# A change to a kernel

A Trainium2 kernel in raw Bass. Each change is traced through the code before it is run; then its result is given, and at the end why.

## The inputs

The reference program's inputs, by name, type and shape:

~~~text
x: float32 [6250, 96]
src: int32 [100000]
dst: int32 [100000]
edge_attr_4: float32 [100000, 4]
L0_gnn_W: float32 [96, 96]
L0_gnn_b: float32 [96]
L1_gnn_W_node: float32 [96, 96]
L1_gnn_b_node: float32 [96]
L1_gnn_g_node: float32 [96]
L1_gnn_beta_node: float32 [96]
L1_gnn_W_edge: float32 [4, 96]
L1_gnn_b_edge: float32 [96]
L1_gnn_g_edge: float32 [96]
L1_gnn_beta_edge: float32 [96]
L1_gnn_W_msg: float32 [288, 96]
L1_gnn_b_msg: float32 [96]
L1_gnn_g_msg: float32 [96]
L1_gnn_beta_msg: float32 [96]
L2_gnn_Wl1: float32 [96, 96]
L2_gnn_bl1: float32 [96]
L2_gnn_Wr1: float32 [96, 96]
L2_gnn_Wl2: float32 [96, 96]
L2_gnn_bl2: float32 [96]
L2_gnn_Wr2: float32 [96, 96]
L3_gnn_W1l: float32 [96, 96]
L3_gnn_b1: float32 [96]
L3_gnn_W1r: float32 [96, 96]
L3_gnn_W2l: float32 [96, 96]
L3_gnn_b2: float32 [96]
L3_gnn_W2r: float32 [96, 96]
~~~

## The kernel

This version passes the check below. Parts that the changes do not touch are left out, as marked.

~~~python
import math
from contextlib import ExitStack
import numpy as np
import concourse.bass as bass
from concourse import mybir
P = 128
F = 96
# ... lines 8 to 13 stand in the diff
MSG_EPS = 1e-7
EPS = 1e-5
BIG = 1e38
HC = 8
PARTS = 3
AK = PARTS * PARTS * EDGE_DIM
SLOTS = 4
PACK = 4
REPEAT = 1024
NOW = 2
BATCH = 8
MATRICES = ["W0", "W_node", "W_src", "W_dst", "W_ef"]
BIAS = {"W0": 0}
CONVS = 4
COLUMNS = ["b_node", "g_node", "beta_node", "b_edge", "g_edge", "beta_edge", "b_msg", "g_msg", "beta_msg"]
SOFT, MESSAGE = range(2)
PASSES = [SOFT, MESSAGE]
def joints(n_edges):
    return math.ceil(edge_tiles(n_edges) / P)
def edge_tiles(n_edges):
    return RING * math.ceil(n_edges / (TE * RING))
def node_tiles(n_nodes):
    return GT * math.ceil(n_nodes / (P * GT))
def wait(eng, semaphore, value):
    if not (isinstance(value, int) and value <= 0):
        eng.wait_ge(semaphore, value)
class Chain:
    def __init__(self, eng, semaphore):
        self.eng, self.semaphore, self.base, self.n = eng, semaphore, 0, 0
# ... lines 43 to 46 left out
def build(nc, n_edges, x_in, chunk_last_in, node_rows_in, dst_cols_in, dst_before_in, dst_seq_in, src_cols_in, node_cols_in, next_row_in,
# ... lines 48 to 54 left out
    ET = edge_tiles(n_edges)
    EI = ET // RING
    EP = ET * TE
    NT = node_tiles(n_nodes)
    NG = NT // GT
# ... lines 60 to 64 left out
    CB = math.ceil(CN / P)
    assert CN <= P * HC
    EXT = joints(n_edges)
    KB = NT + EXT
    JOBS = EXT + NT
    assert n_nodes < NP and EXT == 2 and TE <= 2048 and JOBS == 51 and SLOTS == 4
    PARTS_F = PARTS * F
    PACKS = math.ceil(NT / PACK)
    SCATTERS = math.ceil(n_edges / P)
    EARLY = ET * NOW
    LATE = CN - EARLY
    BATCHES = math.ceil((SCATTERS - EARLY) / BATCH)
    assert LATE > 0 and SCATTERS > EARLY
    FIRST_ROUNDS = 7
    ROWS_DONE = [1 + math.ceil((min((i + 1) * P * CH, SCATTERS) - EARLY) / BATCH) for i in range(EXT)]
    assert ROWS_DONE[-1] == BATCHES + 1
    ctx = ExitStack()
    with ctx:
        def sb(name, shape, t=f32):
            return ctx.enter_context(nc.sbuf_tensor(name, shape, t))
        def dram(name, shape, t=f32):
            return nc.dram_tensor(name, shape, t, kind="Internal").ap()
        def sem(name):
            return ctx.enter_context(nc.semaphore(name))
        def ring_sems(name):
            return [sem(f"{name}{s}") for s in range(RING)]
        def sems(suffix, names):
            return {n: sem(f"{n}_{suffix}") for n in names.split()}
# ... lines 93 to 98 left out
        CELLS = JOBS * P * KB * P
        adj_all = dram("adj", [CELLS + (RING * NOW + LATE) * P, 1], f16)
        adj = adj_all[0:CELLS, :].rearrange("(t p c) a -> t p (c a)", p=P, c=KB * P)
# ... lines 102 to 106 left out
        soft_sums_t = soft_sums.rearrange("(t p c) f -> t p (c f)", p=P, c=CH)
        sums_t = sums.rearrange("(t p c) f -> t p (c f)", p=P, c=CH)
        flag_t = flag_dram.rearrange("(t e) -> t e", e=2 * TE)
        caps_t = caps_dram[1:EP + 1].rearrange("(t e) -> t e", e=2 * TE)
        def node_rows(table, g):
            return table.rearrange("(k p) f -> p k f", p=P)[:, bass.ds(g * GT, GT), :]
        gather_table = [relu_table, src_table]
        ident = sb("ident", [P, P])
        ones = sb("ones", [P, P])
        W = {n: sb(f"m_{n}", [F, F]) for n in MATRICES if n not in BIAS}
        W.update({n: sb(f"m_{n}", [F + 1, F]) for n in BIAS})
        col = {n: sb(f"c_{n}", [F, 1]) for n in COLUMNS}
        w_edge = sb("w_edge", [AK, F])
        w_edge_parts = sb("w_edge_parts", [AK, F], bf16)
        w_ef_scaled = sb("w_ef_scaled", [F, F])
        x_sb = sb("x_sb", [P, NT, F])
        hidden = sb("hidden", [P, NP])
        h_sb = hidden[:, 0:NT * F].rearrange("p (k f) -> p k f", f=F)
        node_feat = hidden[0:F, :]
        z_sb = hidden[:, 0:NT * F].rearrange("p (k f) -> p k f", f=F)
        end_row = sb("end_row", [P, NT], i32)
        dst_row = sb("dst_row", [P, NT], i32)
        first_rank = sb("first_rank", [1, CN], i32)
# ... lines 130 to 136 stand in the diff
            used = [0]
            def part(parts, width):
                used[0] += width
                assert used[0] <= tensor.shape[1], (used[0], tensor.shape)
                return tensor[0:parts, used[0] - width:used[0]]
# ... lines 142 to 148 stand in the diff
        out_ring = sb("out_ring", [P, RING, CH, 2 * F])
        ranks = sb("ranks", [P, RING, TE], i8)
        flags = sb("flags", [F, RING, TE], i8)
        attr = sb("attr", [AK, RING, TE], bf16)
        dump = sb("dump", [F, GC])
        relu_dump = sb("relu_dump", [F, TE])
        second = sb("second", [P, 7680])
        early = sb("early", [P, KB * PARTS_F // 2])
        parts_of_y = [t[:, 0:KB * PARTS_F // 2].bitcast(bf16).rearrange("p (b c f) -> p b c f", c=PARTS, f=F)
                      for t in (early, second)]
        soft = parts_of(second)
        last_max = soft(F, 1 + RING * TE)
        caps = soft(F, RING * TE // 2).bitcast(bf16).rearrange("p (s e) -> p s e", s=RING)
        weight = soft(F, 2 * TE).rearrange("p (b e) -> p b e", b=2)
        weighted = soft(F, 2 * TE).rearrange("p (b e) -> p b e", b=2)
        message = parts_of(second)
        h_ring = message(F, 2 * TE).rearrange("p (b e) -> p b e", b=2)
        rank_hot = message(P, 2 * TE).rearrange("p (b e) -> p b e", b=2)
        keys = message(P, RING * TE).rearrange("p (b e) -> p b e", b=RING)
        same = message(P, CH * TE // 2).bitcast(bf16).rearrange("p (c e) -> p c e", c=CH)
        nodes = parts_of(second)
        grp, xg, res, sq, ng, dg = [nodes(P, GT * F).rearrange("p (k f) -> p k f", f=F) for _ in range(6)]
        fa, fx = nodes(F + 1, GC), nodes(F, GC)
        first = parts_of(area)
        seq_now, seq_before, seq_int = [first(P, SEQ).bitcast(i32) for _ in range(3)]
# ... lines 174 to 180 left out
        shared = KB * PARTS_F // 2 - CN
        src_cols = early[:, shared:].bitcast(i32)
        setup = parts_of(early[:, 0:shared])
        zeros = setup(P, KB * P // 4).bitcast(f16)
# ... lines 185 to 188 left out
        is_in = setup(P, GT * P).rearrange("p (k e) -> p k e", e=P)
        search_rows = [t.bitcast(i32).rearrange("p (k e) -> p k e", e=P) for t in (
            out_ring.rearrange("p s c f -> p (s c f)")[:, 0:HALF_GROUPS * GC],
            area[:, NT * 2 * F:NT * 2 * F + (NG - HALF_GROUPS) * GC])]
# ... lines 193 to 198 left out
        cells(P, KB * P // 4)
# ... lines 200 to 202 left out
        next_row, next_cols = sb("next_row", [P, ET], i32), sb("next_cols", [P, EXT], i32)
        joint_row, joint_block = sb("joint_row", [P, ET]), sb("joint_block", [P, EXT])
        joint_low, joint_tile = sb("joint_low", [P, EXT], i32), sb("joint_tile", [P, EXT], i32)
        joint_at, joint_cell = sb("joint_at", [P, EXT]), sb("joint_cell", [P, EXT], i32)
        tail = parts_of(area)
# ... lines 208 to 217 left out
        links = area[:, 2 * KB * P // 2:2 * KB * P // 2 + NT * EXT * P // 2].bitcast(f16)\
# ... lines 219 to 222 left out
        weigh = sb("weigh", [P, TE + (CH - 1) * P], bf16)
        early_cols = slice(0, (CH - 1) * P)
        own_cols = slice((CH - 1) * P, CH * P)
# ... lines 226 to 234 left out
        ef_sum, ef_sq = sb("ef_sum", [F, ET]), sb("ef_sq", [F, ET])
        mg_sum, mg_sq = sb("mg_sum", [F, ET]), sb("mg_sq", [F, ET])
        nd_sum, nd_sq = sb("nd_sum", [F, NG]), sb("nd_sq", [F, NG])
# ... lines 238 to 245 left out
        mean, rstd = sb("mean", [P, GT]), sb("rstd", [P, GT])
# ... lines 247 to 258 left out
        ps = ctx.enter_context(nc.psum_tensor("ps", [P, 8, 512], f32))
        def bank(b, parts=P, width=512):
            return ps[0:parts, b, 0:width]
        def projected_pack(b):
            return ps[:, 4 + 2 * b:6 + 2 * b, :].rearrange("p b (k n) -> p (b k) n", n=2 * P)
        DECAY_BANK = 4
        ROW_NUMBERS, WEIGHTS_BANK = 4, 5
        weigh_words = bank(WEIGHTS_BANK, P, (TE + (CH - 1) * P) // 2)
        weigh_ps = weigh_words.bitcast(bf16)
        def node_major(b):
            return ps[:, b:b + 2, :].rearrange("p b (k n) -> p (b k) n", n=P)
        def feature_major(b):
            return ps[0:F, b:b + 2, :].rearrange("p b n -> p (b n)")[:, 0:GC]
        weights_landed, x_landed = sem("weights_landed"), sem("x_landed")
        cols_landed, seq_landed = sem("cols_landed"), sem("seq_landed")
        pool_step, consts_made = sem("pool_step"), sem("consts_made")
        dve_step = sem("dve_step")
        flag_made = sem("flag_made")
        attr_in_landed, w_split = sem("attr_in_landed"), sem("w_split")
        attr_cast, attr_left = sem("attr_cast"), sem("attr_left")
        soft_stored, later_stored = sem("soft_stored"), sem("later_stored")
        WEIGHTS = len(MATRICES) + len(BIAS) + CONVS + len(COLUMNS)
        SOFT_STORES, LATER_STORES = 3 + 2 * PARTS, 2 + CB
        ranks_summed, ranks_made = sem("ranks_summed"), sem("ranks_made")
        starts_made = sem("starts_made")
# ... lines 284 to 290 stand in the diff
        coefs_made, ef_bias_summed = sem("coefs_made"), sem("ef_bias_summed")
        diags_made, rows_spread = sem("diags_made"), sem("rows_spread")
        idx_landed = sem("idx_landed")
# ... lines 294 to 300 stand in the diff
        ends_ready = sem("ends_ready")
        var_summed, rooted = sem("var_summed"), sem("rooted")
        coef_var_made, coef_rooted = sem("coef_var_made"), sem("coef_rooted")
        EDGE = "turned summed back copied"
        edge = [sems(f"e{p}", EDGE + {SOFT: " hid hrelu squared maxed scored parted expd weighed wrapped",
                                      MESSAGE: " hid hrelu squared relued placed counted"}[kind])
                for p, kind in enumerate(PASSES)]
        node = [sems(f"n{p}", "copied mixed normed kept taken"
                     + {SOFT: " prepared turned turned2 copied2 src_made src_kept dst_made dst_kept dst_stored stored nh_made"
                              " nh_kept nh_squared"}.get(kind, ""))
                for p, kind in enumerate(PASSES)]
        cells_in_landed, cells_made, joint_cells_made = sem("cells_in_landed"), sem("cells_made"), sem("joint_cells_made")
        keys_turned, keys_kept, keys_stored = sem("keys_turned"), sem("keys_kept"), sem("keys_stored")
        keys_landed = [sem(f"keys_landed{h}") for h in range(RING // 2)]
        zeros_made, adj_cleared, marked, redirected, joint_ones_made = (
            sem("zeros_made"), sem("adj_cleared"), sem("marked"), sem("redirected"), sem("joint_ones_made"))
        adj_made = [sem(f"adj_made{s}") for s in range(RING)]
        constants_kept = sem("constants_kept")
        late_redirected = sem("late_redirected")
        late_made, adj_ready = [sem(f"late_made{b}") for b in range(2)], sem("adj_ready")
        joint_landed, links_landed, linked = sem("joint_landed"), sem("links_landed"), sem("linked")
        held = sem("held")
        elsewhere_made = sem("elsewhere_made")
        slot_landed = [sem(f"slot_landed{s}") for s in range(SLOTS)]
        out_landed = [sem(f"out_landed{b}") for b in range(2)]
        conv = sems("conv", "summed_up reduced extended posted turned evicted projected zkept split kept centred rooted"
# ... lines 327 to 335 left out
        def over_tiles(eng, lead, lag=None):
            lead(0, 0)
            for u in range(EI):
                for s in range(RING):
                    if u * RING + s + 1 < ET:
# ... lines 341 to 353 left out
        def over_groups(eng, lead, lag, last=None, chain=None, steps=0, late=False):
# ... lines 355 to 359 left out
            with eng.Fori(1, NG - 1) as g:
# ... lines 361 to 369 left out
            if chain:
                chain.base, chain.n = start + steps * (NG - 1), 0
            lag(NG - 1)
            last(NG - 2)
            last(NG - 1)
# ... lines 375 to 377 left out
        def over_jobs(step, eng, chain=None, steps=0, jobs=JOBS, head=EXT + 1 + SLOTS):
            tail = jobs - SLOTS
            for j in range(head):
                step(j, j % SLOTS, j // SLOTS)
            start = chain.base + chain.n if chain else 0
            rounds = (tail - head) // SLOTS
            assert head + rounds * SLOTS == tail
            with eng.Fori(0, rounds) as u:
                if chain:
                    chain.base, chain.n = u * (SLOTS * steps) + start, 0
                for i in range(SLOTS):
                    step(u * SLOTS + (head + i), (head + i) % SLOTS, u + (head + i) // SLOTS)
                assert not chain or chain.n == SLOTS * steps, chain.n
            if chain:
                chain.base, chain.n = start + rounds * SLOTS * steps, 0
            for j in range(tail, jobs):
                step(j, j % SLOTS, j // SLOTS)
        def over_first_jobs(step, eng, between):
            head, tail = SLOTS + 1, NT - SLOTS
            for j in range(head):
                step(j, j % SLOTS, j // SLOTS)
            middle = head + FIRST_ROUNDS * SLOTS
            for at, rounds in ((head, FIRST_ROUNDS), (middle, (tail - middle) // SLOTS)):
                with eng.Fori(0, rounds) as u:
                    for i in range(at, at + SLOTS):
                        step(u * SLOTS + i, i % SLOTS, u + i // SLOTS)
                if at == head:
                    between()
            assert (tail - middle) % SLOTS == 0
            for j in range(tail, NT):
                step(j, j % SLOTS, j // SLOTS)
        def jobs_in_front(q):
            return NT + JOBS * (q - 1)
        def uses_of_slot(lane, q):
            return len(range(lane, NT, SLOTS)) + len(range(lane, JOBS, SLOTS)) * (q - 1) if q else 0
        def wait_for_tables(eng, p):
            if PASSES[p] == MESSAGE:
                eng.wait_ge(node[p - 1]["stored"], 16 * NG)
                eng.wait_ge(node[p - 1]["dst_stored"], 16 * NT)
        def norms_before(p):
            return NG * p
# ... lines 419 to 422 left out
        def _(sp):
# ... lines 424 to 462 left out
            for p, kind in enumerate(PASSES):
# ... lines 464 to 466 left out
                def load(u, h):
                    s = 2 * h
                    use, t, pair = p * EI + u, u * RING + s, u * (RING // 2) + h
                    one = bass.ds(pair, 1)
                    if kind == MESSAGE:
                        _, firsts = nc.values_load_multi_w_load_instructions(
                            first_rank[0:1, bass.ds(t * CH, 2 * CH)], engines=[mybir.EngineType.SP], min_val=0, max_val=NP,
                            skip_runtime_bounds_check_because="a count of runs, of which there are NP at most")
# ... lines 475 to 487 left out
                    else:
# ... lines 489 to 491 left out
                        wait(sp, e["turned"], t + 2 - RING)
                        sp.dma_start(ranks[:, s:s + 2, :].rearrange("p s e -> p (s e)"),
                                     ranks_t[one, :].to_broadcast([P, 2 * TE])).then_inc(ranks_landed[h], 16)
                        for c in range(2 * CH):
                            sp.dma_start(dst_rows[:, s + c // CH, c % CH, :], dst_table[bass.ds(firsts[c], P), :])\
                              .then_inc(window_landed[s + c // CH], 16)
# ... lines 498 to 501 left out
                if kind == SOFT:
                    for tile in range(EI, JOBS):
# ... lines 504 to 508 left out
                for u in range(1, EI):
# ... lines 510 to 522 left out
            sp.wait_ge(node[-1]["kept"], NG)
            def fill_first(j, lane, nth):
                if not (isinstance(j, int) and j < SLOTS):
                    sp.wait_ge(conv["summed_up"], j - (SLOTS - 1))
# ... lines 527 to 539 left out
            sp.dma_start(links, adj[0:NT, :, NT * P:KB * P].rearrange("t p (e n) -> p t e n", e=EXT)).then_inc(links_landed, 16)
            for q in range(1, CONVS):
                def fill(j, lane, nth):
                    if isinstance(j, int) and j < SLOTS:
                        if q > 1:
                            sp.wait_ge(conv["summed_up"], jobs_in_front(q) - (JOBS - 1 - lane) % SLOTS)
                        elif lane < EXT:
                            sp.wait_ge(conv["summed_up"], NT - (NT - 1 - lane) % SLOTS)
                        else:
                            sp.wait_ge(linked, EXT + NT)
                    else:
                        sp.wait_ge(conv["summed_up"], j + (jobs_in_front(q) - SLOTS + 1))
                    joint = isinstance(j, int) and j < EXT
                    at = NT + j if joint else j - EXT
                    width = NT if joint else KB
                    tile = adj[at, :, 0:width * P] if isinstance(at, int) else \
                        adj[bass.ds(at, 1), :, :].rearrange("a p c -> (a p) c")
# ... lines 557 to 561 left out
        def _(pool):
# ... lines 563 to 574 left out
            nc.gpsimd.memset(ident[:, :], 0.0)
# ... lines 576 to 580 left out
            nc.gpsimd.affine_select(out=ident[:, :], in_=ident[:, :], compare_op=ALU.not_equal, fill=1.0, base=0,
                                    pattern=[[-1, P]], channel_multiplier=1)
            nc.gpsimd.affine_select(out=shift, in_=shift, compare_op=ALU.not_equal, fill=1.0, base=1,
                                    pattern=[[-1, P]], channel_multiplier=1)
            chain.do(nc.gpsimd.affine_select(out=tri_bf[:, :], in_=tri_bf[:, :], compare_op=ALU.is_ge, fill=0.0, base=0,
                                             pattern=[[1, P]], channel_multiplier=-1))
            nc.gpsimd.affine_select(out=shift, in_=shift, compare_op=ALU.not_equal, fill=1.0, base=1 - P,
                                    pattern=[[-1, P]], channel_multiplier=1)
            nc.gpsimd.memset(tri_bf[0:1, :], 0.0).then_inc(consts_made, 1)
            nc.gpsimd.memset(zeros, 0.0).then_inc(zeros_made, 1)
            nc.gpsimd.memset(one_h[:, :], 1.0)
            nc.gpsimd.memset(weigh[:, early_cols], float(REPEAT))
            chain.do(nc.gpsimd.memset(weigh[:, CH * P - P:], 1.0))
            nc.gpsimd.affine_select(out=weigh[:, own_cols], in_=weigh[:, own_cols], compare_op=ALU.is_ge, fill=float(REPEAT),
                                    base=0, pattern=[[1, P]], channel_multiplier=-1)
            iota(iota_p[:, :], [[0, 1]], 1)
            nc.gpsimd.iota(elsewhere[:, :, :], pattern=[[P * NOW, RING], [P, NOW]], base=CELLS, channel_multiplier=1)
            nc.gpsimd.iota(joint_row[:, :], pattern=[[1, ET]], base=NP, channel_multiplier=0,
                           allow_small_or_imprecise_dtypes=True)
            nc.gpsimd.iota(joint_block[:, :], pattern=[[1, EXT]], base=NT, channel_multiplier=0,
                           allow_small_or_imprecise_dtypes=True).then_inc(consts_made, 1)
            pool.wait_ge(chunk_found, 1)
            for k in range(NT):
                g = k // GT
# ... lines 605 to 623 stand in the diff
                    for c in range(NOW):
                        pool.indirect_dma_start(
                            out=adj_all, out_offset=bass.IndirectOffsetOnAxis(ap=cell_ring[:, s, c:c + 1], axis=0),
                            in_=copies_ring[:, s, c:c + 1], in_offset=None).then_inc(adj_made[s], 16)
                if kind == SOFT:
                    pool.wait_ge(idx_landed, 16)
                    for t in range(ET):
                        gather(t)
                else:
                    pool.wait_ge(adj_cleared, 16 * 2 * JOBS)
                    for t in range(ET + 2):
                        if t < ET:
                            gather(t)
                        if t >= 3:
                            scatter(t - 3)
                    scatter(ET - 1)
                    pool.wait_ge(joint_cells_made, 1)
                    for i in range(EXT):
                        pool.indirect_dma_start(
                            out=adj_all, out_offset=bass.IndirectOffsetOnAxis(ap=joint_cell[:, i:i + 1], axis=0),
                            in_=one_h[:, :], in_offset=None).then_inc(joint_ones_made, 16)
                def ends_of(g):
                    groups = p * len(range(g % 2, NG, 2)) + g // 2 + 1
                    pool.wait_ge(ends_landed[g % 2], 16 * GT * groups)
                    pool.sem_inc(ends_ready, 1)
                pool.wait_ge(index_made, 1)
                for s in range(RING):
                    pool.wait_ge(sums_stored[s], 16 * EI * (p + 1))
                for g in range(NG):
                    for k in range(g * GT, (g + 1) * GT):
                        wide = 2 * F if kind == SOFT else F
                        pool.indirect_dma_start(out=ends[:, k, 0:wide], out_offset=None,
# ... lines 656 to 660 left out
                ends_of(NG - 1)
                if kind == MESSAGE:
# ... lines 663 to 667 left out
                    for s in range(RING):
                        pool.wait_ge(adj_made[s], 16 * NOW * EI)
                    pool.wait_ge(joint_ones_made, 16 * EXT)
                    pool.sem_inc(adj_ready, 1)
                    for i in range(BATCHES):
                        for c in range(i * BATCH, min((i + 1) * BATCH, SCATTERS - EARLY)):
                            pool.indirect_dma_start(
                                out=adj_all, out_offset=bass.IndirectOffsetOnAxis(ap=cell_late[:, c:c + 1], axis=0),
# ... lines 676 to 679 left out
                if kind == SOFT:
# ... lines 681 to 683 left out
                    for g in range(NG):
                        pool.wait_ge(n["dst_kept"], g + 1)
                        for k in range(GT):
                            at = dst_row[:, g * GT + k:g * GT + k + 1]
                            pool.indirect_dma_start(out=dst_table, out_offset=bass.IndirectOffsetOnAxis(ap=at, axis=0),
                                                    in_=dg[:, k, :], in_offset=None).then_inc(n["dst_stored"], 16)
        @block.tensor
        def _(pe):
# ... lines 692 to 700 left out
            for b in range(CB):
                m = min(P, CN - b * P)
                nc.tensor.matmul(ps[0:m, 4 + b // 4, (b % 4) * P:(b % 4 + 1) * P], starts[:, b * P:b * P + m], tri_bf[:, :],
                                 start=True, stop=True)
            for h in range(2):
                last = nc.tensor.matmul(bank(2 + h, 1, CN // 2), ones_bf[:, :], starts[:, h * CN // 2:(h + 1) * CN // 2],
                                        start=True, stop=True)
            last.then_inc(ranks_summed, 1)
            pe.wait_ge(summed_up_to, 1)
            nc.tensor.matmul(bank(7, P, NT), shift, up_to, start=True, stop=True).then_inc(shifted, 1)
            pe.wait_ge(deg_made, 1)
            pe.wait_ge(ranks_made, 1)
            nc.tensor.matmul(bank(3, P, NT), tri[:, :], has[:, :], start=True, stop=True)
            nc.tensor.matmul(bank(4, P, NT), ones[:, :], has[:, :], start=True, stop=True).then_inc(prefix_summed, 1)
            pe.wait_ge(soft_stored, 16 * SOFT_STORES)
            pe.wait_ge(weights_landed, 16 * WEIGHTS)
            for p, kind in enumerate(PASSES):
                e, n = edge[p], node[p]
                def project(u, s):
                    t = u * RING + s
                    wait(pe, attr_landed[s // 2], (p * EI + u + 1) * 16)
                    wait(pe, e["hrelu"], t - 1)
                    nc.tensor.matmul(bank(6 + s % 2, F), w_edge_parts[:, :], attr[:, s, :], start=True, stop=True)\
# ... lines 724 to 733 stand in the diff
                    wait(pe, e["hrelu"], t + 1)
# ... lines 735 to 746 stand in the diff
                def turn_back(u, s):
                    t = u * RING + s
                    wait(pe, e["summed"], t + 1)
                    wait(pe, e["copied"], t if kind == SOFT else t - 1)
                    for r, b in ((sum_ring, 2), (num_ring, 3)) if kind == SOFT else ((sum_ring, 2 + s % 2),):
                        for c in range(CH):
                            last = nc.tensor.transpose(ps[:, b, c * F:(c + 1) * F],
                                                       r[:, (s * CH + c) * P:(s * CH + c + 1) * P], ident[0:F, 0:F])
                    last.then_inc(e["back"], 1)
                def turn_and_project(u, s):
                    turn(u, s)
                    project(u, s)
                def score_and_turn_back(u, s):
                    score(u, s)
                    tile_before(turn_back, u, s)
                if kind == SOFT:
                    over_tiles(pe, turn_and_project, lambda u, s: two_before(turn_back, u, s))
                    for s in (RING - 2, RING - 1):
                        turn_back(EI - 1, s)
                elif kind == MESSAGE:
                    pe.wait_ge(coefs_made, 1)
                    nc.tensor.matmul(bank(2, F, 1), W["W_ef"][:, :], t_ef[:, :], start=True, stop=True)\
                      .then_inc(ef_bias_summed, 1)
                    over_tiles(pe, project, score_and_turn_back)
                    turn_back(EI - 1, RING - 1)
                    pe.wait_ge(e["counted"], ET)
                    pe.wait_ge(diags_made, 1)
                    pe.wait_ge(e["copied"], ET)
# ... lines 775 to 777 left out
                if kind == SOFT:
                    pe.wait_ge(cells_made, 1)
                    pe.wait_ge(e["hrelu"], ET)
                    for b in range(CB):
                        m = min(P, CN - b * P)
                        last = nc.tensor.transpose(ps[0:m, 6 + b // 4, (b % 4) * P:(b % 4 + 1) * P],
                                                   key[:, b * P:b * P + m].bitcast(f32), ident[:, :])
# ... lines 785 to 787 left out
                def turn_nodes(g):
# ... lines 789 to 791 left out
                    for k in range(GT):
                        last = nc.tensor.transpose(feature_major(0)[:, k * P:(k + 1) * P], grp[:, k, :], ident[:, :])
                    last.then_inc(n["turned"], 1)
                def mix(g):
                    pe.wait_ge(n["copied"], g + 1)
                    wait(pe, taken, g)
                    for k in range(GT):
# ... lines 799 to 801 left out
                def project_nodes(g):
                    pe.wait_ge(n["normed"], g + 1)
                    wait(pe, n["copied2"], g)
                    for k in range(GT):
                        last = nc.tensor.transpose(feature_major(2)[:, k * P:(k + 1) * P], ng[:, k, :], ident[:, :])
# ... lines 807 to 809 left out
                    for k in range(GT):
# ... lines 811 to 818 left out
                    for k in range(GT):
# ... lines 820 to 822 left out
                def turn_features(g):
                    pe.wait_ge(n["copied"], g + 1)
                    wait(pe, taken, g)
                    for k in range(GT):
                        last = nc.tensor.transpose(node_major(4)[:, k, 0:F], fx[:, k * P:(k + 1) * P], ident[0:F, 0:F])
# ... lines 828 to 832 left out
            def turn_into(q, k, b, source):
                wait(pe, conv["evicted"], two_back(q * NT, k))
                nc.tensor.transpose(bank(2 + b, F, P), source, ident[:, :]).then_inc(conv["turned"], 1)
# ... lines 836 to 841 left out
            def turn_pack(q, g, source_of):
                wait(pe, conv["evicted"], two_packs_back(q * NT, g))
                for k in pack_tiles(g):
                    at = k % PACK * P
                    last = nc.tensor.transpose(bank(2 + g % 2, F)[:, at:at + P], source_of(k), ident[:, :])
                last.then_inc(conv["turned"], len(pack_tiles(g)))
            def project_pack(q, g):
# ... lines 849 to 851 left out
                for k in pack_tiles(g):
                    at = k % PACK * P
                    last = nc.tensor.matmul(projected_pack(g % 2)[:, k % PACK, 0:2 * F], turned_pack[:, g % 2, at:at + P],
# ... lines 855 to 862 left out
            for g in range(PACKS + 1):
                if g < PACKS:
                    pe.wait_ge(node[-1]["kept"], (pack_end(0, g) - 1) // GT + 1)
# ... lines 866 to 891 left out
            def link_pack(g):
                wait(pe, conv["posted"], two_packs_back(0, g))
                for k in pack_tiles(g):
                    at = k % PACK * F
                    for e in range(EXT):
                        for c in range(PARTS):
                            last = nc.tensor.matmul(bank(g % 2)[:, at:at + F], links[:, k, e, :], y[:, NT + e, c, :],
# ... lines 899 to 908 left out
            for q in range(1, CONVS):
                y = parts_of_y[q % 2]
                turn_at, project_at = (28, 38) if q % 2 else (12, 26)
                def sum_up(j, lane, nth):
# ... lines 913 to 922 left out
                    for s in range(NT if joint else KB):
# ... lines 924 to 934 left out
                        last = nc.tensor.matmul(bank(b, P, PARTS_F), slots[:, lane, s, :],
                                                y[:, s, :, :].rearrange("p c f -> p (c f)"), start=s == 0,
                                                stop=s == (NT if joint else KB) - 1)
# ... lines 938 to 940 left out
        def _(act):
# ... lines 942 to 953 left out
            act.dma_start(next_row[:, :], next_row_in.to_broadcast([P, ET])).then_inc(cells_in_landed, 16)
# ... lines 955 to 960 left out
            for p, kind in enumerate(PASSES):
# ... lines 962 to 978 left out
                def copy_back(u, s):
                    use, t = p * EI + u, u * RING + s
                    wait(act, e["back"], t + 1)
                    wait(act, sums_stored[s], use * 16)
                    if kind == SOFT:
                        for half, b in ((0, 2), (1, 3)):
                            last = nc.scalar.activation(out_ring[:, s, :, half * F:(half + 1) * F],
                                                        bank(b, P, CH * F).rearrange("p (c f) -> p c f", f=F), ACT.Copy)
# ... lines 987 to 990 left out
                    else:
                        o = out_ring[:, s, 0:CH // 2, :].rearrange("p c f -> p (c f)")
                        nc.scalar.activation(o, bank(2 + s % 2, P, CH * F), ACT.Copy).then_inc(e["copied"], 1)
# ... lines 994 to 1008 left out
                def relu_features(u, s):
                    t = u * RING + s
                    wait(act, e["hid"], t + 1)
                    wait(act, e["turned"], t - 1)
                    nc.scalar.activation(h_ring[:, s % 2, :], bank(6 + s % 2, F), ACT.Relu, bias=col["b_edge"][:, :])\
                      .then_inc(e["hrelu"], 1)
                def relu_message(u, s):
                    t = u * RING + s
                    wait(act, e["turned"], t + 1)
# ... lines 1018 to 1020 left out
                if kind == SOFT:
                    over_tiles(act, soften, lambda u, s: two_before(copy_back, u, s))
                    for s in (RING - 2, RING - 1):
                        copy_back(EI - 1, s)
                elif kind == MESSAGE:
# ... lines 1026 to 1029 left out
                    copy_back(EI - 1, RING - 1)
# ... lines 1031 to 1041 left out
                def copy_turned(g):
                    wait(act, n["mixed"], g)
                    act.wait_ge(n["turned"], g + 1)
# ... lines 1045 to 1049 left out
                def keep_sources(g):
                    act.wait_ge(n["src_made"], g + 1)
                    wait(act, n["stored"], g * 16)
                    nc.scalar.activation(xg, node_major(6)[:, 0:GT, 0:F], ACT.Copy).then_inc(n["src_kept"], 1)
# ... lines 1054 to 1074 left out
                if kind == SOFT:
                    over_groups(act, copy_turned, root_and_features, late=True)
                    for step in (copy_result, keep_sources, node_features):
                        step(NG - 1)
                else:
                    over_groups(act, norm_features, root_and_keep)
            def evict_into(q, k, b):
                act.wait_ge(conv["turned"], k + (q * NT + 1))
# ... lines 1083 to 1089 left out
            def evict_pack(q, g):
                act.wait_ge(conv["turned"], pack_end(q * NT, g))
# ... lines 1092 to 1136 left out
        def _(dve):
            v = nc.vector
            chain = Chain(dve, dve_step)
            def every(t, g):
                return of_group(t, g).unsqueeze(2).to_broadcast([P, GT, F])
            def by_feature(r):
                return r[:, :].unsqueeze(1).to_broadcast([P, GT, F])
# ... lines 1144 to 1172 left out
            v.tensor_scalar(cap16, flag8, 2.0 * BIG, -BIG, ALU.mult, ALU.add).then_inc(flag_made, 1)
            for t in (ef_sum, ef_sq, mg_sum, mg_sq):
                v.memset(t[:, :], 0.0)
            dve.wait_ge(attr_in_landed, 32)
            chain.do(v.tensor_copy(w_part[0][:, :], w_edge[:, :]))
            chain.do(v.tensor_tensor(w_rest[:, :], w_edge[:, :], w_part[0][:, :], ALU.subtract))
            chain.do(v.tensor_copy(w_part[1][:, :], w_rest[:, :]))
            chain.do(v.tensor_tensor(w_rest[:, :], w_rest[:, :], w_part[1][:, :], ALU.subtract))
            v.tensor_copy(w_part[2][:, :], w_rest[:, :]).then_inc(w_split, 1)
            dve.wait_ge(cols_landed, 32)
            v.tensor_tensor(starts[:, :], seq_int, before_int, ALU.not_equal).then_inc(starts_made, 1)
            dve.wait_ge(ranks_summed, 1)
            for b in range(CB):
                m = min(P, CN - b * P)
                v.tensor_copy(rank8[0:m, b, :], ps[0:m, 4 + b // 4, (b % 4) * P:(b % 4 + 1) * P])
            for h in range(2):
                chain.do(v.tensor_copy(started[:, h * CN // 2:(h + 1) * CN // 2], bank(2 + h, 1, CN // 2)))
            now = running[:, :]
            chain.do(v.tensor_tensor_scan(out=now, data0=started, data1=started, initial=0.0, op0=ALU.add, op1=ALU.bypass))
            chain.do(v.tensor_tensor(now, now, started, ALU.subtract))
            chain.do(v.tensor_tensor(now, now, starts[0:1, :], ALU.add))
            chain.do(v.tensor_scalar(now, now, -1.0, None, ALU.add))
# ... lines 1195 to 1201 stand in the diff
            v.scalar_tensor_tensor(up_to, chunk_f, float(P), within, ALU.mult, ALU.add).then_inc(summed_up_to, 1)
            dve.wait_ge(summed_up_to, 1)
            chain.do(v.tensor_scalar(end_f[:, :], up_to, -1.0, 0.0, ALU.add, ALU.max))
            dve.wait_ge(shifted, 1)
            chain.do(v.tensor_tensor(deg[:, :], up_to, bank(7, P, NT), ALU.subtract))
            v.tensor_copy(deg[0:1, 0:1], up_to[0:1, 0:1])
            chain.do(v.tensor_tensor(deg[0:1, 1:NT], up_to[0:1, 1:NT], bank(7, 1, NT - 1), ALU.subtract))
            chain.do(v.tensor_scalar(tile_ready[:, :], bank(7, 1, NT), float(EARLY * P), float(BATCH * P - 1 - EARLY * P),
                                     ALU.max, ALU.add))
            chain.do(v.tensor_scalar(tile_ready[:, :], tile_ready[:, :], (BATCH * P).bit_length() - 1, None,
                                     ALU.logical_shift_right))
            chain.do(v.tensor_scalar(tile_ready[:, :], tile_ready[:, :], 1.0, float(BATCHES + 1), ALU.add, ALU.min))
            v.tensor_scalar(has[:, :], deg[:, :], 1.0, None, ALU.min).then_inc(deg_made, 1)
            dve.wait_ge(deg_made, 1)
            chain.do(v.tensor_scalar(rdeg[:, :], deg[:, :], 1.0, None, ALU.max))
            chain.do(v.reciprocal(rdeg[:, :], rdeg[:, :]))
            chain.do(v.tensor_tensor(rdeg[:, :], rdeg[:, :], has[:, :], ALU.mult))
            chain.do(v.tensor_copy(end_i[:, :], end_f[:, :]))
            chain.do(v.tensor_scalar(end_j[:, :], end_i[:, :], P - 1, CH // 2, ALU.bitwise_and, ALU.logical_shift_left))
            chain.do(v.tensor_scalar(end_row[:, :], end_i[:, :], 7, CH - 1, ALU.logical_shift_right, ALU.bitwise_and))
            chain.do(v.tensor_tensor(end_j[:, :], end_j[:, :], end_row[:, :], ALU.bitwise_or))
            chain.do(v.tensor_scalar(end_i[:, :], end_i[:, :], 9, 9, ALU.logical_shift_right, ALU.logical_shift_left))
# ... lines 1224 to 1241 left out
            def cells_of_edges():
# ... lines 1243 to 1246 left out
                by_tile = lambda t: t.rearrange("p (t c) -> p t c", c=CH)
                spread = lambda t: t.unsqueeze(2).to_broadcast([P, ET, CH])
# ... lines 1249 to 1259 left out
                chain.do(v.scalar_tensor_tensor(node_cols, w1, float(KB), src_block, ALU.mult, ALU.add))
# ... lines 1261 to 1266 left out
                chain.do(v.scalar_tensor_tensor(joint_tile[:, :], joint_at[:, :], float(KB), joint_block[:, :], ALU.mult, ALU.add))
# ... lines 1268 to 1270 left out
                for b in range(0, CB, 4):
                    n = min(4, CB - b)
                    whole_blocks = n if (b + n) * P <= CN else n - 1
                    chain.do(v.tensor_copy(key_rows[:, b:b + whole_blocks, :].rearrange("p b n -> p (b n)"),
                                           ps[:, 6 + b // 4, 0:whole_blocks * P]))
                m = CN - (CB - 1) * P
                v.tensor_copy(key_rows[0:m, CB - 1, :], ps[0:m, 6 + (CB - 1) // 4, (CB - 1) % 4 * P:((CB - 1) % 4 + 1) * P])\
# ... lines 1278 to 1290 left out
            for p, kind in enumerate(PASSES):
                e, n = edge[p], node[p]
                wait_for_tables(dve, p)
                def start_from_zero():
                    at = RING * TE - 1
                    chain.do(v.memset(sum_ring[:, at:at + 1], 0.0))
                    if kind == SOFT:
                        chain.do(v.memset(num_ring[:, at:at + 1], 0.0))
                        chain.do(v.memset(last_max[:, 0:1], -BIG))
                def last_of(r, s):
                    at = s * TE - 1 if s else RING * TE - 1
                    return r[:, at:at + 1]
                def slot(r, s):
                    return r[:, s * TE:(s + 1) * TE]
                def place(u, s):
                    t = u * RING + s
                    wait(dve, ranks_landed[s // 2], (u + 1) * 16)
                    wait(dve, e["turned"], t - 1)
                    v.tensor_tensor(rank_hot[:, s % 2, :], ranks[:, s, :], bank(ROW_NUMBERS), ALU.is_equal)\
                     .then_inc(e["placed"], 1)
                def count_copies(u, s):
# ... lines 1312 to 1314 left out
                    for c in range(CH):
                        around = weigh_ps[:, (CH - 1 - c) * P:(CH - 1 - c) * P + TE]
                        last = v.scalar_tensor_tensor(same[:, c, :], keys[:, s, :], key[:, bass.ds(t * CH + c, 1)].bitcast(f32),
                                                      around, ALU.is_equal, ALU.mult,
                                                      accum_out=copies[:, bass.ds(t * CH + c, 1)])
# ... lines 1320 to 1336 left out
                def scan(u, s):
                    t = u * RING + s
                    wait(dve, e["squared"] if kind == MESSAGE else e["turned"], t + 1)
                    wait(dve, flags_landed[s // 2], (p * EI + u + 1) * 16)
# ... lines 1341 to 1345 left out
                def running_max(u, s):
                    t, b = u * RING + s, s % 2
                    wait(dve, e["turned"], t + 1)
                    wait(dve, flags_landed[s // 2], (p * EI + u + 1) * 16)
# ... lines 1350 to 1369 left out
                if kind == MESSAGE:
                    dve.wait_ge(edge[0]["squared"], ET)
                    norm_coefs(1, ef_sum[:, :], ef_sq[:, :], n_edges, col["g_edge"], col["beta_edge"], s_ef, t_ef)
                    v.tensor_scalar(w_ef_scaled[:, :], W["W_ef"][:, :], s_ef[:, :], None, ALU.mult).then_inc(coefs_made, 1)
                    dve.wait_ge(node[0]["nh_squared"], NG)
# ... lines 1375 to 1384 left out
                elif kind == MESSAGE:
                    over_tiles(dve, place_and_redirect, scan)
                    dve.wait_ge(elsewhere_made, 1)
                    for s in range(RING):
                        dve.wait_ge(sums_stored[s], 16 * EI * (p + 1))
# ... lines 1390 to 1396 left out
                else:
                    chain.do(v.memset(turned_in[F:F + 1, :, :], 1.0))
                    chain.do(v.memset(turned_pack[F:F + 1, :, :], 1.0))
                    dve.wait_ge(e["squared"], ET)
                    norm_coefs(3, mg_sum[:, :], mg_sq[:, :], n_edges, col["g_msg"], col["beta_msg"], s_mg, t_mg)
                    v.tensor_scalar(diag_s[:, :], ident[0:F, 0:F], s_mg[:, :], None, ALU.mult)
                    v.tensor_scalar(diag_t[:, :], ident[0:F, 0:F], t_mg[:, :], None, ALU.mult).then_inc(diags_made, 1)
# ... lines 1404 to 1406 left out
                mixed = node_major(4)[:, 0:GT, 0:F]
# ... lines 1408 to 1413 left out
                def layer_norm(g):
                    chain.do(v.reduce_sum(mean[:, :], res, axis=X))
                    chain.do(v.tensor_scalar(mean[:, :], mean[:, :], 1.0 / F, None, ALU.mult))
                    chain.do(v.tensor_tensor(res, res, mean[:, :].unsqueeze(2).to_broadcast([P, GT, F]), ALU.subtract))
# ... lines 1418 to 1422 left out
                    v.tensor_tensor(ng, res, rstd[:, :].unsqueeze(2).to_broadcast([P, GT, F]), ALU.mult)\
                     .then_inc(n["normed"], 1)
                def soft_prepare(g):
                    dve.wait_ge(ends_ready, p * NG + g + 1)
                    e_g = ends[:, bass.ds(g * GT, GT), :]
# ... lines 1428 to 1431 left out
                    wait(dve, n["turned"], g)
# ... lines 1433 to 1439 left out
                def keep_destinations(g):
                    dve.wait_ge(n["dst_made"], g + 1)
                    wait(dve, n["dst_stored"], g * 16 * GT)
                    v.tensor_copy(dg, node_major(6)[:, 0:GT, 0:F]).then_inc(n["dst_kept"], 1)
                def join(g):
                    dve.wait_ge(ends_ready, p * NG + g + 1)
                    wait(dve, n["normed"], g)
                    chain.do(v.tensor_tensor(res, ends[:, bass.ds(g * GT, GT), 0:F], every(has, g), ALU.mult))
# ... lines 1448 to 1496 left out
            def extend(i):
                dve.wait_ge(linked, i + 1)
                dve.wait_ge(held, NT if i else SLOTS + 1 + FIRST_ROUNDS * SLOTS)
# ... lines 1500 to 1506 left out
            def post_pack(g):
                dve.wait_ge(linked, pack_end(EXT, g))
                wait(dve, conv["turned"], two_packs_back(NT, g))
# ... lines 1510 to 1519 left out
            for q in range(1, CONVS):
                def finish(j, lane, nth):
# ... lines 1522 to 1531 left out
                    if q < CONVS - 1:
                        wait(dve, conv["turned"], two_back((q + 1) * NT, k))
                    if q == 1:
                        wait(dve, conv["kept"], k - 1)
                    if q == CONVS - 1:
                        if isinstance(k, int) and k < 2:
                            dve.wait_ge(conv["turned"], (q + 1) * NT)
# ... lines 1539 to 1556 left out
                    if q == 2:
                        dve.wait_ge(conv["turned"], k + ((q + 1) * NT + 1))
# ... lines 1559 to 1613 left out
~~~

## The check

Each version is built for the chip and then run in the instruction-level simulator with its race detector on. The run must end, and the outputs must be finite and agree with the reference within bounds. A version can fail by a data race, a semaphore race, a deadlock, NaN or inf, wrong values, a read of memory that it has not written, or a refusal by the build. The simulator fills memory that was never written with NaN and refuses most reads of bytes that still belong to an earlier tile.

## Change 1, to the kernel above

~~~diff
--- before.py
+++ after.py
@@ -8,6 +8,7 @@
 CH = 4
 TE = CH * P
 RING = 4
+AHEAD = 8
 GT = 7
 GC = GT * P
 EDGE_DIM = 4
@@ -130,7 +131,7 @@
         deg, has, rdeg = sb("deg", [P, NT]), sb("has", [P, NT]), sb("rdeg", [P, NT])
         def of_group(t, g):
             return t[:, bass.ds(g * GT, GT)]
-        area = sb("area", [P, max(NT * 2 * F, 2 * RING * (TE + CH * F), SLOTS * KB * P // 2)])
+        area = sb("area", [P, max(NT * 2 * F, 2 * RING * TE + (RING + AHEAD) * CH * F, SLOTS * KB * P // 2)])
         slots = area[:, 0:SLOTS * KB * P // 2].bitcast(f16).rearrange("p (s b n) -> p s b n", s=SLOTS, n=P)
         ends = area[:, 0:NT * 2 * F].rearrange("p (k f) -> p k f", f=2 * F)
         def parts_of(tensor):
@@ -142,7 +143,7 @@
             return part
         HALF_GROUPS = NG // 2
         ring = parts_of(area)
-        src_rows = ring(P, RING * CH * F).rearrange("p (s c f) -> p s c f", s=RING, c=CH)
+        src_rows = ring(P, AHEAD * CH * F).rearrange("p (s c f) -> p s c f", s=AHEAD, c=CH)
         sum_ring = ring(F, RING * TE)
         num_ring = ring(F, RING * TE)
         dst_rows = ring(P, RING * CH * F).rearrange("p (s c f) -> p s c f", s=RING, c=CH)
@@ -284,7 +285,11 @@
         lasts_landed, lasts_ready, lasts_summed, chunk_found = (
             sem("lasts_landed"), sem("lasts_ready"), sem("lasts_summed"),
             sem("chunk_found"))
-        rows_landed = [sem(f"rows_landed{h}") for h in range(math.ceil(NG / 2))]
+        rows_gathered = [sem(f"rows_gathered{h}") for h in range(AHEAD)]
+        FOUND = [16 * GT * min(2, NG - 2 * h) if 2 * h < NG else 0 for h in range(AHEAD)]
+        def rows_by(p, t):
+            h = t % AHEAD
+            return FOUND[h] + 16 * CH * (p * len(range(h, ET, AHEAD)) + t // AHEAD + 1)
         summed_up_to, shifted, deg_made, prefix_summed = (
             sem("summed_up_to"), sem("shifted"), sem("deg_made"), sem("prefix_summed"))
         index_made, relu_made = sem("index_made"), sem("relu_made")
@@ -294,7 +299,6 @@
         flags_landed, attr_landed, ranks_landed = [
             [sem(f"{name}{h}") for h in range(RING // 2)]
             for name in ("flags_landed", "attr_landed", "ranks_landed")]
-        src_gathered = ring_sems("src_gathered")
         window_landed = ring_sems("window_landed")
         sums_stored = ring_sems("sums_stored")
         ends_landed = [sem(f"ends_landed{b}") for b in range(2)]
@@ -605,19 +609,19 @@
                 rows, at = (search_rows[0], k) if g < HALF_GROUPS else (search_rows[1], k - HALF_GROUPS * GT)
                 pool.indirect_dma_start(out=rows[:, at, :], out_offset=None, in_=node_rows_in,
                                         in_offset=bass.IndirectOffsetOnAxis(ap=chunk_i[:, k:k + 1], axis=0))\
-                    .then_inc(rows_landed[g // 2], 16)
+                    .then_inc(rows_gathered[g // 2], 16)
             for p, kind in enumerate(PASSES):
                 e, n = edge[p], node[p]
                 if p == 0:
                     pool.wait_ge(soft_stored, 16 * SOFT_STORES)
                 wait_for_tables(pool, p)
                 def gather(t):
-                    s = t % RING
-                    wait(pool, e["turned"], t - RING + 1)
+                    s = t % AHEAD
+                    wait(pool, e["turned"], t - AHEAD + 1)
                     for c in range(t * CH, (t + 1) * CH):
                         pool.indirect_dma_start(out=src_rows[:, s, c % CH, :], out_offset=None, in_=gather_table[p],
                                                 in_offset=bass.IndirectOffsetOnAxis(ap=src_cols[:, c:c + 1], axis=0))\
-                            .then_inc(src_gathered[s], 16)
+                            .then_inc(rows_gathered[s], 16)
                 def scatter(t):
                     s = t % RING
                     pool.wait_ge(redirected, t + 1)
@@ -724,10 +728,10 @@
                       .then_inc(e["hid"], 1)
                 def turn(u, s):
                     t = u * RING + s
-                    wait(pe, src_gathered[s], (p * EI + u + 1) * 16 * CH)
+                    wait(pe, rows_gathered[t % AHEAD], rows_by(p, t))
                     wait(pe, e["weighed"] if kind == SOFT else e["summed"], t - 1)
                     for c in range(CH):
-                        last = nc.tensor.transpose(ps[0:F, s % 2, c * P:(c + 1) * P], src_rows[:, s, c, :], ident[:, :])
+                        last = nc.tensor.transpose(ps[0:F, s % 2, c * P:(c + 1) * P], src_rows[:, t % AHEAD, c, :], ident[:, :])
                     last.then_inc(e["turned"], 1)
                 def score(u, s):
                     t = u * RING + s
@@ -735,12 +739,12 @@
                     wait(pe, e["summed"], t - 1)
                     wait(pe, e["squared"], t - 1)
                     nc.tensor.matmul(bank(s % 2, F), w_ef_scaled[:, :], h_ring[:, s % 2, :], start=True, stop=False)
-                    wait(pe, src_gathered[s], (p * EI + u + 1) * 16 * CH)
+                    wait(pe, rows_gathered[t % AHEAD], rows_by(p, t))
                     wait(pe, window_landed[s], (u + 1) * 16 * CH)
                     wait(pe, e["placed"], t + 1)
                     for c in range(CH):
                         at = slice(c * P, (c + 1) * P)
-                        nc.tensor.matmul(ps[0:F, s % 2, at], src_rows[:, s, c, :], ident[:, :], start=False, stop=False)
+                        nc.tensor.matmul(ps[0:F, s % 2, at], src_rows[:, t % AHEAD, c, :], ident[:, :], start=False, stop=False)
                         last = nc.tensor.matmul(ps[0:F, s % 2, at], dst_rows[:, s, c, :], rank_hot[:, s % 2, at],
                                                 start=False, stop=c == CH - 1)
                     last.then_inc(e["turned"], 1)
@@ -1195,7 +1199,7 @@
             v.tensor_copy(first_rank[:, :], now).then_inc(ranks_made, 1)
             for g in range(NG):
                 rows, at = (search_rows[0], g) if g < HALF_GROUPS else (search_rows[1], g - HALF_GROUPS)
-                dve.wait_ge(rows_landed[g // 2], 16 * GT * min(2, NG - g // 2 * 2))
+                dve.wait_ge(rows_gathered[g // 2], FOUND[g // 2])
                 chain.do(v.tensor_tensor(is_in, rows[:, at * GT:(at + 1) * GT, :],
                                          of_group(node_number, g).unsqueeze(2).to_broadcast([P, GT, P]), ALU.is_le))
                 chain.do(v.reduce_sum(of_group(within, g), is_in, axis=X))
~~~

### Trace

1. Hunks in order.
- Constant `AHEAD = 8`.
- `area` is sized with `2 * RING * TE + (RING + AHEAD) * CH * F`.
- `src_rows` gets 8 slots instead of 4, which moves `sum_ring`, `num_ring` and `dst_rows` up inside `area`.
- `rows_landed` (4 semaphores) becomes `rows_gathered` (8), with `FOUND` and `rows_by`.
- `src_gathered` (4) goes.
- Pool: search gathers increment `rows_gathered[g // 2]`; `gather(t)` uses slot `t % AHEAD`, waits for `turned` at `t - AHEAD + 1` and increments `rows_gathered[s]`.
- PE: `turn` and `score` wait with `rows_by` and read slot `t % AHEAD`.
- DVE: the search waits for `FOUND[g // 2]`.

2. Sizes. `JOBS == 51` and `EXT == 2` give NT = 49, KB = 51, NG = 7, HALF_GROUPS = 3, GC = 896. The new ring is 3072 + 2048 + 2048 + 1536 = 8704 columns. The old `area` was max(9408, 7168, 13056) = 13056, and the new one is max(9408, 8704, 13056) = 13056. There is no growth, and the assertion in `part` holds. Semaphores number 4 + 4 before and 8 after, so the limit is no nearer.

3. Are the indices legal? `over_tiles` prints `for u in range(EI)` and `gather` runs under `for t in range(ET)`, so t is a Python integer and `t % AHEAD`, `rows_by` and list indexing are static. Transpose and matmul operands keep [P, F] from SBUF. The engine rules are unaffected.

4. Slot reuse. `gather(8)` writes slot 0 after `turned >= 1`, meaning tile 0's last transpose (SOFT) or last matmul (MESSAGE) has completed, and with it tile 0's reads of `src_rows`. A middle trip, t = 100, uses slot 4 and waits for 93, so tiles 0 to 92 are turned, tile 92 = 100 - 8 among them. The last, t = ET - 1, waits for ET - 8, so tile ET - 9 is done. The line `wait(pool, e["turned"], t - AHEAD + 1)` closes reuse.

5. Values in steady state. `FOUND` is 224, 224, 224, 112, 0, 0, 0, 0 (group 6 stands alone in h = 3). Tile 0 waits for 224 + 64 = 288 on lane 0, tile 8 for 352. Tile 8's increments are issued only after PE passed tile 0's wait and turned it, so those two do not mix. In pass 1 the count adds `len(range(h, ET, AHEAD))` uses, which is exact even when ET is not a multiple of 8. Pass 1 gathers start behind `wait_for_tables`, after the SOFT pass was consumed. These waits are sound taken by themselves.

6. Can the message loop deadlock? Pool issues `gather(t)`, then `scatter(t - 3)`, which needs `redirected` at t - 2. Gathers for t and earlier are already issued by then, and the new `turned` wait is weaker than the old one. No cycle appears from these lines.

7. The joined semaphore at the seam. Pool's order is: `chunk_found`, then 49 search gathers (14 on lane 0, worth 224), then `pool.wait_ge(soft_stored, 16 * SOFT_STORES)`, then `pool.wait_ge(idx_landed, 16)`, then `gather(0)` to `gather(7)`, whose `turned` waits are at most 0 and so are skipped. Nothing printed makes Pool wait for the search gathers to land or for DVE to have passed `dve.wait_ge(rows_gathered[g // 2], FOUND[g // 2])`.

8. Does `soft_stored` or `idx_landed` carry that order? The stores themselves are left out. The name and count, `3 + 2 * PARTS`, match the caps and the split weight parts; the `CB` rank blocks fit `LATER_STORES`. DVE increments `flag_made` and `w_split` before `starts`, the ranks, `first_rank` and the search loop. On that reading `soft_stored` can be complete while DVE is still computing ranks. `idx_landed` is a single DMA, apparently of the indices in `src_cols`. PE does wait for `summed_up_to` before its own `soft_stored`, but Pool waits for nothing from PE there.

9. Values of the mix. With 13 of the 14 search gathers on lane 0 landed, the count is 208. One gather of tile 0 adds 16 and gives 224, so DVE's wait passes while a search row is still absent. Does the common Pool queue prevent this? The Trainium skill, on DMA, states that DMAs through one engine or queue are not ordered in completion, and that two DMAs in flight sharing a semaphore let a later one's increments fill an earlier one's count. That is this shape exactly. Previously `rows_landed` and `src_gathered` were separate, so the mix could not occur. Lanes 1 to 3 have the same fault with tiles 1 to 3; lanes 4 to 7 have no DVE waiter.

10. Does widening `src_rows` touch early data? Slots 4 to 7 cover columns 1536 to 3072 of `area`, where `first` places `seq_now`, `seq_before` and `seq_int`. DVE reads `seq_int` for `starts` after `w_split`. If SEQ lies between 768 and 1535, `seq_int` lies in the newly covered part, and `gather(4)` could write it without an order against that read. SEQ is left out, so this remains possible only. `search_rows[1]` starts at 9408 and is clear. `tail` is left out.

11. PE's first wait on lane 0, 288, needs all 14 + 4 DMAs, and `summed_up_to` precedes it, so PE is not misled. The exposed wait is DVE's search wait.

12. Weighing. Slot reuse, sizes, counts and progress hold. The fault followed furthest is the shared `rows_gathered`: DVE's wait at `FOUND` can be met by early tile gathers that no printed line holds back. A data race over `seq_int` ranks second, for want of SEQ. A pass would need the unseen stores to order Pool behind the search. The forecast is a semaphore race.

Verdict before the run: it fails with a semaphore race (chance of passing: 22 in 100).

### Result

The version failed with a semaphore race.

~~~text
SemaphoreRace: Pool (I-7719) increments semaphore 121:rows_gathered0 from 224 to 240 and is not ordered after DVE (I-35802)'s wait for it >= 224, which can be met by Pool (I-7570) (incremented it to 16), Pool (I-7573) (incremented it to 32), Pool (I-7576) (incremented it to 48), Pool (I-7579) (incremented it to 64), Pool (I-7582) (incremented it to 80), Pool (I-7585) (incremented it to 96), Pool (I-7588) (incremented it to 112), Pool (I-7591) (incremented it to 128), Pool (I-7594) (incremented it to 144), Pool (I-7597) (incremented it to 160), Pool (I-7600) (incremented it to 176), Pool (I-7603) (incremented it to 192), Pool (I-7606) (incremented it to 208), Pool (I-7609) (incremented it to 224) and also by Pool (I-7573) (incremented it to 32), Pool (I-7576) (incremented it to 48), Pool (I-7579) (incremented it to 64), Pool (I-7582) (incremented it to 80), Pool (I-7585) (incremented it t
~~~

## Trying a fix

Steps 7 and 9 found it: Pool's I-7719 lifts `rows_gathered0` from 224 to 240, unordered after DVE's wait for `FOUND[0]` = 224. Pool must first wait for `summed_up_to`, which DVE raises after all four lanes' search waits; this needs no new semaphore.

~~~diff
--- before.py
+++ after.py
@@ -615,4 +615,5 @@
                 if p == 0:
                     pool.wait_ge(soft_stored, 16 * SOFT_STORES)
+                    pool.wait_ge(summed_up_to, 1)
                 wait_for_tables(pool, p)
                 def gather(t):
~~~

Every tile gather's increment now follows DVE's search waits on lanes 0 to 3, and the read of `seq_int` as well. DVE reaches `summed_up_to` from search gathers that Pool has already issued, so no cycle appears. The count of semaphores stays. The remaining risk is a left-out user of `area` columns below 8704 that the enlarged ring now overlaps, which the first message could have hidden. Chance of passing: 77 in 100.

The patched version passed the check.

The run confirms that one wait on `summed_up_to` is enough for the check; no chip ran it. It cures the fault: tile increments come after DVE's search waits. It also holds back lanes 4 to 7, where DVE has no search wait, and gives up overlap between the first eight tiles' gathers and the search. The feared clash in `area` did not show. The split of the semaphores by user, which would also keep the counts apart, was not tried, so "Pool must first wait" is too strong.

## Why change 1 failed

The deciding rule is on the Trainium skill's DMA page: DMAs in flight that share a semaphore can fill each other's counts, which on trn2 left data stale. A chip can thus be harmed, in `is_in`. When a wait counts DMA increments, an increment that it did not count is safe only when it is ordered after the wait or after the increments that it counted.

Before the change `rows_landed` and `src_gathered` kept the two users' counts apart.

The trace in hindsight. The forecast was right, for the right cause. Steps 7 and 9 decided it.

Step 10 is false in its range: "If SEQ lies between 768 and 1535". `seq_int` spans 2·SEQ to 3·SEQ, so it overlaps columns 1536 to 3072 for SEQ from 513 to 1535, and lies wholly inside only from 768 to 1024. The step also places `seq_now` in these columns, but `seq_now` spans 0 to SEQ and so ends below column 1536 for every SEQ in the step's range.

Step 8 guessed at left-out stores; the message settles that no order held. Step 10 rests on the unseen SEQ and stays open for the failing version. The patched version keeps the slots where the change put them, but its gathers follow DVE's read of `seq_int`, so its pass does not show whether the two overlap.

To carry over. When a change merges two DMA completion semaphores into one, check for each existing wait whether the later user's increments can start before the earlier user's full count has landed. Issue order on the same Pool queue does not give that order.
